# A change to a kernel

A Trainium2 kernel in raw Bass. Each change is traced through the code before it is run; then its result is given, and at the end why.

## The inputs

The reference program's inputs, by name, type and shape:

~~~text
L0_attn_hidden_states: float32 [16, 256, 128]
L0_attn_Wq: float32 [128, 1024]
L0_attn_Wkv: float32 [128, 2048]
L0_attn_Wo: float32 [1024, 128]
L0_attn_bo: float32 [128]
L0_ffn_signatures_raw: float32 [64, 128]
L0_ffn_knot_values: float32 [8]
L0_ffn_temperature: float32 [1]
L0_ffn_compress_w1: float32 [128, 32]
L0_ffn_compress_b1: float32 [32]
L0_ffn_compress_w2: float32 [32, 2]
L0_ffn_compress_b2: float32 [2]
L0_ffn_spline_w1: float32 [64, 2, 16]
L0_ffn_spline_b1: float32 [64, 16]
L0_ffn_spline_w2: float32 [64, 16, 1]
L0_ffn_spline_b2: float32 [64, 1]
L0_ffn_directions: float32 [64, 128]
L0_ffn_norm_gamma: float32 [128]
L0_ffn_norm_beta: float32 [128]
L0_ffn_output_scale: float32 [1]
L1_attn_wq_lin: float32 [128, 128]
L1_attn_bq_lin: float32 [128]
L1_attn_wk_lin: float32 [128, 128]
L1_attn_bk_lin: float32 [128]
L1_attn_wv_lin: float32 [128, 128]
L1_attn_bv_lin: float32 [128]
L1_attn_wq_loc: float32 [128, 128]
L1_attn_bq_loc: float32 [128]
L1_attn_wk_loc: float32 [128, 128]
L1_attn_bk_loc: float32 [128]
L1_attn_wv_loc: float32 [128, 128]
L1_attn_bv_loc: float32 [128]
L1_attn_wo: float32 [128, 128]
L1_attn_bo: float32 [128]
L1_attn_wg1: float32 [384, 128]
L1_attn_bg1: float32 [128]
L1_attn_wg2: float32 [128, 128]
L1_attn_bg2: float32 [128]
L1_attn_rel_bias: float32 [129, 16]
L1_attn_ln_g: float32 [128]
L1_attn_ln_b: float32 [128]
L1_ffn_ln_g: float32 [128]
L1_ffn_ln_b: float32 [128]
L1_ffn_Wq: float32 [128, 1024]
L1_ffn_Wk: float32 [128, 1024]
L1_ffn_Wv: float32 [128, 1024]
L1_ffn_q_scale: float32 [16, 1, 64]
L1_ffn_k_scale: float32 [16, 1, 64]
L1_ffn_Wo: float32 [1024, 128]
L1_ffn_gate_w: float32 [128, 8]
L1_ffn_gate_b: float32 [8]
L1_ffn_w1: float32 [8, 128, 512]
L1_ffn_b1: float32 [8, 512]
L1_ffn_w2: float32 [8, 512, 128]
L1_ffn_b2: float32 [8, 128]
~~~

## The kernel

This version passes the check below. Parts that the changes do not touch are left out, as marked.

~~~python
import concourse.bass as bass
from concourse import mybir
from collections import namedtuple
from contextlib import ExitStack
F32 = mybir.dt.float32
BF16 = mybir.dt.bfloat16
ALU = mybir.AluOpType
ACT = mybir.ActivationFunctionType
AX = mybir.AxisListType.X
NB, S, D = 16, 256, 128
P = 128
NT = S // P
NP = 2
TT = NP * NT
TOK = NP * S
NH, DH = 16, 64
NC = NH * DH // P
CL, TPC, KN = 8, 8, 8
TILES = CL * TPC
GRID, COMP = 16, 32
WH, WD = 16, 8
QT = 64
HALF = 32
KEY0 = [0, 32, 96, 128]
NE, FF = 8, 512
FC = FF // P
EPS = 1e-5
NEG = -1e30
CAUSAL_FILL = -1e9
TBL = 2 * GRID + GRID + GRID + 1 + D
COLS = {}
ROWS = {}
def _place(table, names):
    at = 0
    for name, n in names:
        table[name] = (at, n)
        at += n
    return at
N_COLS = _place(COLS, [("l1_g", 1), ("l1_b", 1), ("bq_lin", 1), ("bq_loc", 1), ("bk_loc", 1), ("bv_loc", 1),
                       ("bg1", 1), ("bg2", 1), ("f_g", 1), ("f_b", 1), ("cb1", 1), ("oscale", 1), ("temp", 1),
                       ("qs", NC), ("ks", NC), ("b1", NE * FC), ("headmask", WH)])
N_ROWS = _place(ROWS, [("bo0", D), ("gamma", D), ("beta", D), ("bk_lin", D), ("bv_lin", D), ("bo1", D),
                       ("f_g", D), ("f_b", D), ("gate_b", NE), ("knots", KN), ("jlo", KN - 1), ("jhi", KN - 1),
                       ("first", 8)])
ORDER = {
# ... lines 46 to 63 left out
    ("both", "tensor"):
# ... lines 65 to 67 left out
        "110101010000000000000000000001000100000000020000022000202200222222",
    ("both", "scalar"):
        "110010011111110010011111001100111111110000111100001111000011111111000011110000011110001111111111"
        "111111011110011101111101111111100000111100001111000011110000111100001111000011110000111100000111"
        "110001110100111111101111111111111110111010100111001110000000000000000000000000000000002222022222"
        "222",
    ("both", "gpsimd"):
        "000111010111100001100110011110101010111111111111101010101010011100010101010101011001000000110",
    ("both", "sync"):
        "1111101111",
    ("last", "vector"):
        "000000000000010000111111101001111100110111101001111011111111011110011000111100001110000000001101"
        "111010000111100010011110000011101110000111010000111110000001111100010111100000111000110010000000"
        "00000000000000000000000000000000000",
    ("last", "tensor"):
        "001000000010011011111001100111100101011111110011001001111100000011110010011110000111010001011100"
        "010111010100011011001001011101000111100100011111000000110010000000000000000000000000000000000000"
        "00",
    ("last", "scalar"):
        "000000000010111110011000111001111111111111000000001111000011110000111100001111000011110000111100"
        "001111000011111000001110000000000000000000000000000000000000",
    ("last", "gpsimd"):
        "000011101101110011010100110010110001101010110100000",
}
KINDS = ["first", "both", "both", "last"]
def merged(order, *programs):
    for program in programs:
        next(program, None)
    for n in order or "0" * 9999:
        next(programs[int(n)], None)
def whole_net(nc, d):
    ctx = ExitStack()
    with ctx:
        def sb(name, shape, dt=F32):
            return ctx.enter_context(nc.sbuf_tensor(name, shape, dt))
        def sem(name):
            return ctx.enter_context(nc.semaphore(name))
        cols = sb("cols", [P, N_COLS])
        rows = sb("rows", [P, N_ROWS])
        ident = sb("ident", [P, P])
        ident_bf = sb("ident_bf", [P, P], BF16)
        causal = sb("causal", [P, P], BF16)
        W0 = sb("W0", [P, 2, NH * DH])
        wv0 = sb("wv0", [P, NH * DH])
        wo0 = sb("wo0", [P, NC, D])
        router = sb("router", [P, CL + TILES])
        cw1 = sb("cw1", [P, COMP])
        cw2 = sb("cw2", [COMP + 1, 2])
        tbl = sb("tbl", [TILES, TBL])
# ... lines 117 to 122 left out
        wo2 = sb("wo2", [P, NC, D])
        gate_w = sb("gate_w", [P, NE])
        WB = 3
        wbuf = sb("wbuf", [P, 2 * WB * FF])
# ... lines 127 to 129 left out
        half_neg = sb("half_neg", [P, 32])
# ... lines 131 to 138 left out
        GQ = sb("GQ", [P, NH, S])
# ... lines 140 to 183 left out
        def part(n):
            used[0] += n
            return spare[:, used[0] - n:used[0]]
# ... lines 187 to 200 left out
        VW = sb("VW", [P, NP, 4, WH, WD + 1])
# ... lines 202 to 204 left out
        xh = sb("xh", [P, TT, D])
        xn2 = sb("xn2", [P, TT, D])
        yo = xn2
        h2T = sb("h2T", [P, TOK])
        QK = sb("QK", [P, 2, NC, S])
# ... lines 210 to 221 left out
        st2 = sb("st2", [P, TT, 6])
        mv2 = sb("mv2", [P, TT, 2])
        ve2 = sb("ve2", [P, 1, TT])
        rstd2 = sb("rstd2", [P, 1, TT])
        gl = sb("gl", [P, TT, NE])
# ... lines 227 to 229 left out
        acc = sb("acc", [P, TT, D])
# ... lines 231 to 245 left out
        ps = ctx.enter_context(nc.psum_tensor("ps", [P, 8, 512], F32))
        bank1 = [ps[:, n, :] for n in range(4)]
        bank2 = [ps[:, 4 + n, :] for n in range(4)]
        def col(name, n=0, w=1):
            at = COLS[name][0] + n
            return cols[:, at:at + w]
        def row(name):
            at, n = ROWS[name]
            return rows[:, at:at + n]
        def row_t(name):
            at, n = ROWS[name]
            return rows[:, at:at + n].unsqueeze(1).broadcast_to((P, TT, n))
        def tri(ap, a):
            return ap.rearrange("p (a n) -> p a n", a=a)
# ... lines 260 to 278 left out
        with nc.Block(no_gpsimd_drain=True) as block:
            @block.sync
            def _(sp):
                for dst, src in qk_loads:
                    sp.dma_start(dst, src).then_inc(w_qk, 16)
                for dst, src in small_loads:
                    sp.dma_start(dst, src).then_inc(w_small, 16)
                for dst, src in first_loads:
                    sp.dma_start(dst, src).then_inc(w_first, 16)
                for dst, src in rest_loads:
                    sp.dma_start(dst, src).then_inc(w_rest, 16)
                for dst, src in second_loads:
                    sp.dma_start(dst, src).then_inc(w_second, 16)
                sp.wait_ge(w_first, 16 * len(first_loads))
            @block.gpsimd
            def _(pool):
                for n, (ap, value) in enumerate(((half_neg[:, :], -0.5), (vlin1[:, :, 1, :], 1.0), (gel[COMP:COMP + 1, :], 1.0),
                                                 (VW[:, :, :, :, WD], 1.0), (causal[:, :], 0.0))):
                    nc.gpsimd.memset(ap, value).then_inc(setup_pool, 1)
                    pool.wait_ge(setup_pool, n + 1)
                nc.gpsimd.affine_select(out=causal[:, :], in_=causal[:, :], compare_op=ALU.is_ge, fill=CAUSAL_FILL,
                                        base=0, pattern=[[-1, P]], channel_multiplier=1)
# ... lines 301 to 303 left out
                def link(ins):
                    n[0] += 1
                    ins.then_inc(setup_dve, 1)
                    dve.wait_ge(setup_dve, n[0])
# ... lines 308 to 336 left out
            def _(pe):
                pe.wait_ge(w_qk, 16 * len(qk_loads))
                pe.wait_ge(w_small, 16 * len(small_loads))
                for u in range(4):
                    for j in range(8):
                        last = nc.tensor.transpose(bank1[u][:, j * DH:(j + 1) * DH],
                                                   (wqT, wkT)[u // 2][:, 8 * (u % 2) + j, :], ident[0:DH, 0:DH])
                    last.then_inc(a_ready, 1)
            @block.scalar
            def _(act):
                for u in range(4):
                    act.wait_ge(a_ready, u + 1)
                    nc.scalar.activation(W0[:, u // 2, (u % 2) * 512:(u % 2 + 1) * 512], bank1[u], ACT.Copy,
                                         scale=(DH ** -0.5, 1.0)[u // 2]).then_inc(a_copied, 1)
                act.wait_ge(a_copied, 4)
# ... lines 352 to 370 left out
        COUNT = {}
# ... lines 372 to 473 left out
        PARTS = NB // NP + 1
        base = {}
        def kind(p):
            return 0 if p == 0 else 3 if p == PARTS - 1 else 2 if p == PARTS - 2 else 1
        def start(p):
            base.update((name, sum(COUNT[name][kind(x)] for x in range(p))) for name in names)
            return [(True, False), (True, True), (True, True), (False, True)][kind(p)]
        def order(p, engine):
            return ORDER.get((KINDS[kind(p)], engine))
        def upto(name, n=0):
            return base[name] + n
        class Chain:
            def __init__(self, eng, name):
                self.eng, self.sem, self.n = eng, s[name], upto(name)
            def __call__(self, ins):
                self.n += 1
                ins.then_inc(self.sem, 1)
                yield
                self.eng.wait_ge(self.sem, self.n)
        HP = NH // 2
        Lane = namedtuple("Lane", "tag bank QK V E ET OT nm rs ri sqn ss rn")
        def sem_of(lane, name):
            return s[name + lane.tag]
# ... lines 497 to 499 left out
        second_b = Lane("1", bank1, QK_b, V0, E2_b, ET2_b, OT2_b, nm0, rs0, ri0, sqn_b, ss_b, rn_b)
        def first_sync(sp, next_pair, both):
            if next_pair > PARTS - 2:
                return
            yield
            sp.wait_ge(s["xb_ready"], upto("xb_ready", 1))
            sp.wait_ge(s["proj1"], upto("proj1", 12))
            if not both:
                sp.wait_ge(s["proj2"], upto("proj2", 12))
            sp.dma_start(xT[:, :, :], d["xT"][next_pair, :, :, :])\
                .then_inc(s["x_next"], 16)
            sp.dma_start(xr[:, :, :], d["xr"][next_pair, :, :, :])\
                .then_inc(s["x_next"], 16)
        def first_proj(pe, bank, b, u):
            if u < 8:
                for j in range(2):
                    last = nc.tensor.matmul(bank[:, j * S:(j + 1) * S], W0[:, j, u * P:(u + 1) * P], xT[:, b, :],
                                            start=True, stop=True)
            else:
                t, c = divmod(u - 8, 2)
                last = nc.tensor.matmul(bank, xT[:, b, t * P:(t + 1) * P], wv0[:, c * 512:(c + 1) * 512],
                                        start=True, stop=True)
            return last
        def first_to(L, u):
            if u < 8:
                return L.QK[:, u, :, :]
            t, c = divmod(u - 8, 2)
            return L.V[:, t, c * 512:(c + 1) * 512]
        def first_from(bank, u):
            return tri(bank, 2) if u < 8 else bank
# ... lines 530 to 581 left out
        def first_pe(pe, both):
# ... lines 583 to 648 left out
            def window_weights_T(V):
                pe.wait_ge(s["w_exp"], upto("w_exp", V + 1))
                if V:
                    pe.wait_ge(s["w_et"], upto("w_et", V))
                else:
                    pe.wait_ge(s["vm_ready"], upto("vm_ready", NP))
                for hd in range(4):
                    last = nc.tensor.transpose(bank1[2][:, hd * P:(hd + 1) * P], Sw[:, V % 4, hd, :], ident[:, :])
                last.then_inc(s["w_tr"], 1)
            WU = 8 * NP
# ... lines 659 to 731 left out
        def weights0_T(pe, L, n, g):
            pe.wait_ge(sem_of(L, "norm"), upto("norm" + L.tag, NH * n + g + 1))
            if g >= 1:
                et_wait(pe, L, n, g - 1)
            for k in range(2):
                for t in range(NT):
                    last = nc.tensor.transpose(L.bank[2][:, k * S + t * P:k * S + (t + 1) * P],
                                               L.E[:, g % 4, t, k * P:(k + 1) * P], ident[:, :])
            last.then_inc(sem_of(L, "w_trn"), 1)
        def gate_hidden(b):
            pe = nc.tensor
            pe.wait_ge(s["winT_ready"], upto("winT_ready", b + 1))
            for j, r in enumerate((linT, winT, hT[:, :])):
                last = nc.tensor.matmul(bank1[b][:, 0:S], wg1[:, j, :], r[:, b * S:(b + 1) * S],
                                        start=(j == 0), stop=(j == 2))
            last.then_inc(s["g1_done"], 1)
        def spare_work(pe, bank, n):
            for _ in range(n):
                nc.tensor.matmul(tri(bank, 4), ident_bf[:, :], ident_bf[:, :].unsqueeze(1).broadcast_to((P, 4, P)),
                                 start=True, stop=True)
        def window_T(b):
            nc.tensor.wait_ge(s["w_scaled"], upto("w_scaled", b + 1))
            for t in range(NT):
                last = nc.tensor.transpose(bank1[3][:, t * P:(t + 1) * P], win[:, t, :], ident[:, :])
            last.then_inc(s["win_tr"], 1)
        def et_wait(eng, L, n, g):
            eng.wait_ge(sem_of(L, "et_dve" if g % 2 else "et_act"), upto(("et_dve" if g % 2 else "et_act") + L.tag, 8 * n + g // 2 + 1))
        def transposed(bank, src):
            for t in range(TT):
                last = nc.tensor.transpose(bank[:, t * P:(t + 1) * P], src[:, t, :], ident[:, :])
            return last
        def out_proj(bank, OT, wo):
            for t in range(NT):
                for c in range(NC):
                    last = nc.tensor.matmul(bank[:, t * P:(t + 1) * P], OT[:, c, t * P:(t + 1) * P], wo[:, c, :],
                                            start=(c == 0), stop=(c == NC - 1))
            return last
        def first_heads_act(act, L, b, n, m):
# ... lines 770 to 777 left out
            for u in range(HP + 1):
                for i in range(2):
# ... lines 780 to 790 left out
                    if i == 0 and 1 <= u <= HP:
# ... lines 792 to 795 left out
                        nc.scalar.activation(L.ET[:, g % 4, :, :], tri(L.bank[2], 2), ACT.Copy)\
                            .then_inc(sem_of(L, "et_act"), 1)
        def first_act(act, both):
            if both:
                yield from first_heads_act(act, first_a, 0, 0, None)
# ... lines 801 to 840 left out
            def window_exp(V):
                act.wait_ge(s["w_max"], upto("w_max", V + 1))
                for hd in range(4):
                    ins = nc.scalar.activation(Sw[:, V % 4, hd, :], Sw[:, V % 4, hd, :], ACT.Exp,
                                               bias=nmw[:, V % 4, hd:hd + 1])
                ins.then_inc(s["w_exp"], 1)
            def window_copy(V):
                act.wait_ge(s["w_tr"], upto("w_tr", V + 1))
                if V >= 4:
                    act.wait_ge(s["w_av"], upto("w_av", V - 3))
                nc.scalar.activation(ETw[:, 4 * (V % 4):4 * (V % 4) + 4, :], tri(bank1[2], 4), ACT.Copy)\
                    .then_inc(s["w_et"], 1)
# ... lines 853 to 865 left out
        def layer_norm(link, dve, src, outs, half, k):
            st, mv, ve, rstd = (st1, mv1, ve1, rstd1) if half == 1 else (st2, mv2, ve2, rstd2)
            yield
            for t in range(TT):
                ins = nc.vector.bn_stats(st[:, t, :], src[:, t, :])
            yield from link(ins)
            for t in range(TT):
                ins = nc.vector.bn_aggr(mv[:, t, :], st[:, t, :])
            yield from link(ins)
            for n in range(len(outs)):
                ins = nc.vector.tensor_scalar(ve[:, n, :], mv[:, :, 1], (1.0, 1.0 + EPS)[n], (EPS, EPS * EPS)[n],
                                              ALU.mult, ALU.add)
            ins.then_inc(s[f"ve{half}_ready"], 1)
            yield
            dve.wait_ge(s[f"rstd{half}_ready"], upto(f"rstd{half}_ready", k + 1))
            if half == 2 and k == 0 and upto("y_stored"):
                dve.wait_ge(s["y_stored"], upto("y_stored"))
            last = []
            for n, dst in reversed(list(enumerate(outs))):
                for t in range(TT):
                    ins = nc.vector.tensor_scalar(dst[:, t, :], src[:, t, :], mv[:, t, 0:1], rstd[:, n, t:t + 1],
                                                  ALU.subtract, ALU.mult)
                last.insert(0, ins)
            return last
        def rstd_step(pool, half, k, n=1):
            ve, rstd = (ve1, rstd1) if half == 1 else (ve2, rstd2)
            yield
            pool.wait_ge(s[f"ve{half}_ready"], upto(f"ve{half}_ready", k + 1))
            nc.gpsimd.tensor_tensor(rstd[:, 0:n, :], ve[:, 0:n, :], tri(half_neg[:, 0:n * TT], n), ALU.pow)\
                .then_inc(s[f"rstd{half}_ready"], 1)
# ... lines 896 to 912 left out
        def first_max(link, hot_):
            b = (P, TT, 8)
            yield from link(nc.vector.tensor_reduce(gmax[:, :], gates[:, :, :], AX, ALU.max))
            yield from link(nc.vector.tensor_tensor(gates[:, :, :], gates[:, :, :], gmax[:, :].unsqueeze(2).broadcast_to(b), ALU.is_ge))
            yield from link(nc.vector.tensor_tensor(gates[:, :, :], gates[:, :, :], row_t("first"), ALU.mult))
            yield from link(nc.vector.tensor_reduce(gmax[:, :], gates[:, :, :], AX, ALU.max))
            return nc.vector.tensor_tensor(hot_[:, :, :], gates[:, :, :], gmax[:, :].unsqueeze(2).broadcast_to(b), ALU.is_equal)
# ... lines 920 to 959 left out
        def first_dve(dve, both):
# ... lines 961 to 1004 left out
            G = GRID
            def bc(ap):
                return ap.broadcast_to((P, TT, G))
# ... lines 1008 to 1055 left out
            def scaled(b):
                dve.wait_ge(s["w_av"], upto("w_av", 8 * (b + 1)))
                out = bank1[3][:, 0:NT * WH * (WD + 1)].rearrange("p (h n) -> p h n", n=WD + 1)
                nc.vector.reciprocal(rsw[:, b, :], out[:, :, WD]).then_inc(s["w_sum"], 1)
                dve.wait_ge(s["w_sum"], upto("w_sum", b + 1))
                if b:
                    dve.wait_ge(s["win_tr"], upto("win_tr", b))
                nc.vector.tensor_tensor(win[:, :, :].rearrange("p t (h n) -> p (t h) n", n=WD),
                                        out[:, :, 0:WD],
                                        rsw[:, b, :].unsqueeze(2).broadcast_to((P, NT * WH, WD)), ALU.mult)\
                    .then_inc(s["w_scaled"], 1)
            def win_biased(b):
                dve.wait_ge(s["win_tr"], upto("win_tr", b + 1))
                nc.vector.tensor_scalar(winT[:, b * S:(b + 1) * S], bank1[3][:, 0:S], col("bv_loc"), None, ALU.add)\
                    .then_inc(s["winT_ready"], 1)
            for v in range(4 * NP):
                for i in range(2):
                    yield
                    V = 2 * v + i
# ... lines 1075 to 1119 left out
            if both:
                dve.wait_ge(s["x3_taken"], upto("x3_taken", 1))
                dve.wait_ge(s["tr2"], upto("tr2", 1))
            (yield from layer_norm(link, dve, y1, [x3, xn3], 1, 3))[0].then_inc(s["x3_ready"], 1)
        def first_heads_pool(pool, L, b, n):
            for g in range(NH):
                yield
                pool.wait_ge(sem_of(L, "ri"), upto("ri" + L.tag, NH * n + g + 1))
                nc.gpsimd.tensor_tensor(L.E[:, g % 4, :, :], L.E[:, g % 4, :, :],
                                        L.ri[:, g, :].unsqueeze(2).broadcast_to((P, NT, S)), ALU.mult)\
                    .then_inc(sem_of(L, "norm"), 1)
        def first_pool(pool, both):
            yield
            if both:
                pool.wait_ge(s["x_next"], upto("x_next"))
                pool.wait_ge(s["dve1"], upto("dve1"))
            nc.gpsimd.tensor_tensor(xb[:, :, :], xr[:, :, :], row_t("bo0"), ALU.add).then_inc(s["xb_ready"], 1)
            if both:
                yield from first_heads_pool(pool, first_a, 0, 0)
# ... lines 1139 to 1143 left out
            pool.wait_ge(s["x1_ready"], upto("x1_ready", 1))
            nc.gpsimd.tensor_tensor(xb[:, :, :], x1[:, :, :], row_t("beta"), ALU.add).then_inc(s["x1b_ready"], 1)
            yield from rstd_step(pool, 1, 1)
            yield from rstd_step(pool, 1, 2, 2)
            yield
            pool.wait_ge(s["x2_ready"], upto("x2_ready", 1))
            nc.gpsimd.tensor_tensor(xb[:, :, :], x2[:, :, :], x2[:, :, :], ALU.add).then_inc(s["x2b_ready"], 1)
            pool.wait_ge(s["x2b_ready"], upto("x2b_ready", 1))
            nc.gpsimd.tensor_tensor(xb[:, :, :], xb[:, :, :], row_t("bo1"), ALU.add).then_inc(s["x2b_ready"], 1)
            pool.wait_ge(s["qloc_ready"], upto("qloc_ready", 1))
            for b in range(NP):
# ... lines 1155 to 1162 left out
        def ahead_pe(pe, p):
            for u in range(12 if p < PARTS - 2 else 0):
                yield
                if u == 0:
                    pe.wait_ge(s["x_next"], upto("x_next", 32))
                    if p:
                        pe.wait_ge(s["out_used"], upto("out_used", NE + 1))
                    else:
                        pe.wait_ge(s["y1_ready"], upto("y1_ready", NP))
                if u >= 3:
                    pe.wait_ge(s["pre_copied"], upto("pre_copied", u - 2))
                first_proj(pe, bank2[u % 3], 0, u).then_inc(s["pre_proj"], 1)
        def ahead_act(act, p):
            for u in range(12 if p < PARTS - 2 else 0):
                yield
                act.wait_ge(s["pre_proj"], upto("pre_proj", u + 1))
                if u == 0:
                    act.wait_ge(s["w_sc"], upto("w_sc", 8 * NP))
                    act.wait_ge(s["w_av"], upto("w_av", 8 * NP))
                nc.scalar.activation(first_to(first_a, u), first_from(bank2[u % 3], u), ACT.Copy)\
                    .then_inc(s["pre_copied"], 1)
        QKU = [(half, kind, t) for half in range(2) for kind in range(2) for t in range(NT)]
# ... lines 1185 to 1263 left out
        def second_pe(pe, both):
# ... lines 1265 to 1268 left out
            else:
                pe.wait_ge(s["out_used"], upto("out_used"))
            transposed(bank2[2], xn3).then_inc(s["tr2"], 1)
            pe.wait_ge(s["hT2_ready"], upto("hT2_ready", 1))
            if both:
# ... lines 1274 to 1280 left out
            pe.wait_ge(s["o2_ready"], upto("o2_ready", 1))
            transposed(bank2[2], xn2).then_inc(s["o2_tr"], 1)
            pe.wait_ge(s["o2T_ready"], upto("o2T_ready", 1))
            for t in range(TT):
# ... lines 1285 to 1287 left out
            for e in range(NE + 1):
                for f in range(FC):
                    yield
                    u = FC * e + f
                    if e < NE:
                        if f == 0:
                            pe.wait_ge(s[f"w_e{e % WB}"], upto(f"w_e{e % WB}", 32 * (e // WB + 1)))
                        if u >= 2:
                            pe.wait_ge(s["hid_ready"], upto("hid_ready", u - 1))
                        nc.tensor.matmul(bank2[u % 2], w1[:, e % WB, f * P:(f + 1) * P], h2T[:, :],
                                         start=True, stop=True).then_inc(s["hid_done"], 1)
                    if u == 1:
                        pe.wait_ge(s["gate_ready"], upto("gate_ready", 1))
                        for t in range(TT):
                            last = nc.tensor.transpose(bank2[2][0:NE, t * P:(t + 1) * P], gl[:, t, :], ident[:, :])
                        last.then_inc(s["gate_tr"], 1)
                        pe.wait_ge(s["gateT_ready"], upto("gateT_ready", 1))
                        for t in range(TT):
                            last = nc.tensor.matmul(bank2[3][:, t * P:(t + 1) * P], gateT[:, t * P:(t + 1) * P],
                                                    b2[:, :], start=True, stop=True)
                        last.then_inc(s["out_done"], 1)
                    if e >= 1:
                        x, t = e - 1, f
                        if t == 0:
                            pe.wait_ge(s["hid_ready"], upto("hid_ready", FC * (x + 1)))
                            if x >= 1:
                                pe.wait_ge(s["out_used"], upto("out_used", x))
                        for c in range(FC):
                            last = nc.tensor.matmul(bank2[2 + x % 2][:, t * P:(t + 1) * P],
                                                    hid[:, x % 2, c, t * P:(t + 1) * P], w2[:, x % WB, c, :],
                                                    start=(c == 0), stop=(c == FC - 1))
                        if t == TT - 1:
                            last.then_inc(s["out_done"], 1)
        def weights_T(pe, L, n, g):
            pe.wait_ge(sem_of(L, "norm"), upto("norm" + L.tag, NH * n + g + 1))
            if g >= 1:
                et_wait(pe, L, n, g - 1)
            for j in range(3):
                last = nc.tensor.transpose(L.bank[2][:, j * P:(j + 1) * P], L.E[:, g % 4, j * P:(j + 1) * P], ident[:, :])
            last.then_inc(sem_of(L, "w_trn"), 1)
        def v2_bank(L, u):
            return L.bank[(0, 1, 3, 2)[u]]
        def v2_wait(eng, L, n, u):
            eng.wait_ge(sem_of(L, "v_dve" if u % 2 else "v_act"), upto(("v_dve" if u % 2 else "v_act") + L.tag, 2 * n + u // 2 + 1))
        def qk_bank(L, u):
            return L.bank[(0, 1, 3)[u % 3]]
        def qk_wait(eng, L, n, v):
            kind = QKU[v][1]
            done = sum(1 for x in QKU[:v + 1] if x[1] == kind)
            eng.wait_ge(sem_of(L, "k_copied" if kind else "q_copied"), upto(("k_copied" if kind else "q_copied") + L.tag, 4 * n + done))
        def second_heads_act(act, L, b, n):
            for u in range(0, 4, 2):
# ... lines 1340 to 1358 left out
            for u in range(HP + 1):
                for i in range(2):
# ... lines 1361 to 1371 left out
                    if i == 0 and 1 <= u <= HP:
# ... lines 1373 to 1376 left out
                        nc.scalar.activation(L.ET[:, g % 4, :], L.bank[2][:, 0:384], ACT.Copy)\
                            .then_inc(sem_of(L, "et_act"), 1)
        def second_act(act, both):
            yield
            act.wait_ge(s["x3_ready"], upto("x3_ready"))
            if upto("y_ready"):
                act.wait_ge(s["y_ready"], upto("y_ready"))
            nc.scalar.activation(xh[:, :, :], x3[:, :, :], ACT.Copy).then_inc(s["x3_taken"], 1)
            yield
            act.wait_ge(s["tr2"], upto("tr2", 1))
# ... lines 1387 to 1398 left out
            act.wait_ge(s["gl_ready"], upto("gl_ready", 1))
            nc.scalar.activation(gl[:, :, :], gl[:, :, :], ACT.Exp).then_inc(s["gexp_done"], 1)
            for e in range(NE):
                for f in range(FC):
# ... lines 1403 to 1405 left out
                    if f == 0 and e >= 2:
                        act.wait_ge(s["out_done"], upto("out_done", e))
                    nc.scalar.activation(hid[:, e % 2, f, :], bank2[u % 2], ACT.Gelu_apprx_tanh,
                                         bias=col("b1", e * FC + f)).then_inc(s["hid_ready"], 1)
        def second_heads_dve(dve, L, b, n):
# ... lines 1411 to 1439 left out
            for u in range(HP + 2):
                yield
                if u < HP:
                    dve.wait_ge(sem_of(L, "sc"), upto("sc" + L.tag, HP * n + u + 1))
                    first_bank = 4 if L.bank is bank2 else 0
                    for t in range(NT):
                        ins = nc.vector.tensor_reduce(L.nm[:, 2 * u:2 * u + 2, t],
# ... lines 1447 to 1452 left out
                        h = 2 * u + i
                        dve.wait_ge(sem_of(L, "exp"), upto("exp" + L.tag, 2 * (NH * n + h + 1)))
                        nc.vector.reciprocal(L.ri[:, h, :], L.rs[:, h, :]).then_inc(sem_of(L, "ri"), 1)
                yield
                if u >= 2:
                    dve.wait_ge(sem_of(L, "av"), upto("av" + L.tag, HP * n + u - 1))
                    nc.vector.tensor_copy(L.OT[:, u - 2, :], L.bank[3][:, 0:S]).then_inc(sem_of(L, "ot"), 1)
                yield
                if 1 <= u <= HP:
                    g = 2 * u - 1
                    dve.wait_ge(sem_of(L, "w_trn"), upto("w_trn" + L.tag, NH * n + g + 1))
                    if u >= 3:
                        dve.wait_ge(sem_of(L, "av"), upto("av" + L.tag, HP * n + u - 2))
                    nc.vector.tensor_copy(L.ET[:, g % 4, :], L.bank[2][:, 0:384]).then_inc(sem_of(L, "et_dve"), 1)
            yield
            dve.wait_ge(sem_of(L, "wo_done"), upto("wo_done" + L.tag, n + 1))
            nc.vector.tensor_copy(acc[:, b * NT:(b + 1) * NT, :], tri(L.bank[0][:, 0:S], 2))\
                .then_inc(s["acc_ready"], 1)
        def second_dve(dve, both):
            link = Chain(dve, "dve2")
            if both:
                yield from second_heads_dve(dve, second_a, 0, 0)
                yield from second_heads_dve(dve, second_a, 1, 1)
                dve.wait_ge(s["acc_ready"], upto("acc_ready", NP))
            else:
                yield from second_heads_dve(dve, second_a, 0, 0)
                yield
                dve.wait_ge(s["acc_ready"], upto("acc_ready", NP))
            (yield from layer_norm(link, dve, acc, [xn2], 2, 0))[0].then_inc(s["o2_ready"], 1)
            yield
            b = (P, TT, NE)
            dve.wait_ge(s["gate_done"], upto("gate_done", 1))
            yield from link(nc.vector.tensor_tensor(gl[:, :, :], tri(bank2[3][:, 0:TT * NE], TT), row_t("gate_b"), ALU.add))
            yield from link(nc.vector.tensor_reduce(gm[:, :], gl[:, :, :], AX, ALU.max))
            nc.vector.tensor_tensor(gl[:, :, :], gl[:, :, :], gm[:, :].unsqueeze(2).broadcast_to(b), ALU.subtract)\
                .then_inc(s["gl_ready"], 1)
            yield
            dve.wait_ge(s["gexp_done"], upto("gexp_done", 1))
            yield from link(nc.vector.tensor_reduce(gs[:, :], gl[:, :, :], AX, ALU.add))
            yield from link(nc.vector.reciprocal(gs[:, :], gs[:, :]))
            nc.vector.tensor_tensor(gl[:, :, :], gl[:, :, :], gs[:, :].unsqueeze(2).broadcast_to(b), ALU.mult)\
                .then_inc(s["gate_ready"], 1)
            yield
            dve.wait_ge(s["gate_tr"], upto("gate_tr", 1))
            nc.vector.tensor_copy(gateT[:, :], bank2[2][0:NE, :]).then_inc(s["gateT_ready"], 1)
            dve.wait_ge(s["out_done"], upto("out_done", 1))
            nc.vector.tensor_copy(acc[:, :, :], tri(bank2[3], TT)).then_inc(s["out_used"], 1)
            dve.wait_ge(s["out_used"], upto("out_used", 1))
            for x in range(NE):
                yield
                dve.wait_ge(s["out_done"], upto("out_done", x + 2))
                for t in range(TT):
                    ins = nc.vector.scalar_tensor_tensor(out=acc[:, t, :], in0=bank2[2 + x % 2][:, t * P:(t + 1) * P],
                                                         scalar=gl[:, t, x:x + 1], in1=acc[:, t, :],
                                                         op0=ALU.mult, op1=ALU.add)
                ins.then_inc(s["out_used"], 1)
                yield
                dve.wait_ge(s["out_used"], upto("out_used", x + 2))
            yield
            yield from link((yield from layer_norm(link, dve, acc, [xn2], 2, 1))[0])
            yield from link(nc.vector.tensor_tensor(xn2[:, :, :], xn2[:, :, :], row_t("f_g"), ALU.mult))
            yield from link(nc.vector.tensor_tensor(xn2[:, :, :], xn2[:, :, :], row_t("f_b"), ALU.add))
            dve.wait_ge(s["x3_taken"], upto("x3_taken", 1))
            yield from link(nc.vector.tensor_tensor(acc[:, :, :], xn2[:, :, :], xh[:, :, :], ALU.add))
            (yield from layer_norm(link, dve, acc, [yo], 2, 2))[0].then_inc(s["y_ready"], 1)
        def second_heads_pool(pool, L, b, n):
            for u in range(len(QKU)):
                yield
                pool.wait_ge(sem_of(L, "ss"), upto("ss" + L.tag, 8 * n + u + 1))
                nc.gpsimd.tensor_tensor(L.rn[:, u, :], L.ss[:, u, :], half_neg[:, 0:8], ALU.pow)\
                    .then_inc(sem_of(L, "rn"), 1)
            for g in range(NH):
                yield
                pool.wait_ge(sem_of(L, "ri"), upto("ri" + L.tag, NH * n + g + 1))
                for t in range(NT):
                    o = slice(t * P, t * P + (t + 1) * P)
                    ins = nc.gpsimd.tensor_tensor(L.E[:, g % 4, o], L.E[:, g % 4, o],
                                                  L.ri[:, g, t:t + 1].broadcast_to((P, (t + 1) * P)), ALU.mult)
                ins.then_inc(sem_of(L, "norm"), 1)
        def second_pool(pool, both):
            if both:
                yield from second_heads_pool(pool, second_a, 0, 0)
                yield from second_heads_pool(pool, second_a, 1, 1)
            else:
                yield from second_heads_pool(pool, second_a, 0, 0)
            yield from rstd_step(pool, 2, 0)
            yield from rstd_step(pool, 2, 1)
            yield from rstd_step(pool, 2, 2)
        def second_sync(sp, pair):
            for e in range(NE):
                yield
                if e >= WB:
                    sp.wait_ge(s["out_done"], upto("out_done", e - WB + 2))
                elif e == 0 and upto("out_done"):
                    sp.wait_ge(s["out_done"], upto("out_done"))
                elif e == 0:
                    sp.wait_ge(s["av2"], upto("av2"))
                sp.dma_start(w1[:, e % WB, :], d["w1"][:, e, :]).then_inc(s[f"w_e{e % WB}"], 16)
                sp.dma_start(w2[:, e % WB, :, :], d["w2"][:, e, :, :]).then_inc(s[f"w_e{e % WB}"], 16)
            yield
            sp.wait_ge(s["y_ready"], upto("y_ready", 1))
            sp.dma_start(d["y"][pair, :, :, :], yo[:, :, :])\
                .then_inc(s["y_stored"], 16)
        with nc.Block(no_gpsimd_drain=True) as block:
            @block.vector
            def _(dve):
                for p in range(PARTS):
                    first, second = start(p)
                    if first and second:
                        merged(order(p, "vector"), first_dve(dve, True), second_dve(dve, True))
                    elif first:
                        merged(order(p, "vector"), first_dve(dve, False), first_heads_dve(dve, first_b, 1, 0, 0))
                    else:
                        merged(order(p, "vector"), second_dve(dve, False), second_heads_dve(dve, second_b, 1, 0))
            @block.tensor
            def _(pe):
                for p in range(PARTS):
                    first, second = start(p)
                    if p == 1:
                        pe.wait_ge(w_second, 16 * len(second_loads))
                    if first and second:
                        merged(order(p, "tensor"), first_pe(pe, True), second_pe(pe, True), ahead_pe(pe, p))
                    elif first:
                        merged(order(p, "tensor"), first_pe(pe, False), first_heads_pe(pe, first_b, 1, 0, 0), ahead_pe(pe, p))
                    else:
                        merged(order(p, "tensor"), second_pe(pe, False), second_heads_pe(pe, second_b, 1, 0))
            @block.scalar
            def _(act):
                for p in range(PARTS):
                    first, second = start(p)
                    if first and second:
                        merged(order(p, "scalar"), first_act(act, True), second_act(act, True), ahead_act(act, p))
                    elif first:
                        merged(order(p, "scalar"), first_act(act, False), first_heads_act(act, first_b, 1, 0, 0), ahead_act(act, p))
                    else:
                        merged(order(p, "scalar"), second_act(act, False), second_heads_act(act, second_b, 1, 0))
            @block.gpsimd
            def _(pool):
                for p in range(PARTS):
                    first, second = start(p)
                    if first and second:
                        merged(order(p, "gpsimd"), first_pool(pool, True), second_pool(pool, True))
                    elif first:
                        merged(order(p, "gpsimd"), first_pool(pool, False), first_heads_pool(pool, first_b, 1, 0))
                    else:
                        merged(order(p, "gpsimd"), second_pool(pool, False), second_heads_pool(pool, second_b, 1, 0))
            @block.sync
            def _(sp):
                for p in range(PARTS):
                    first, second = start(p)
                    if first and second:
                        merged(order(p, "sync"), first_sync(sp, p + 1, True), second_sync(sp, p - 1))
                    elif first:
                        merged(order(p, "sync"), first_sync(sp, p + 1, False))
                    else:
                        merged(order(p, "sync"), second_sync(sp, p - 1))
                sp.wait_ge(s["y_stored"], upto("y_stored", 16))
def kernel(**inputs):
    import numpy as np
    import concourse.bacc as bacc
    from concourse.bass_utils import run_bass_kernel_spmd
    x = {k: np.asarray(v) for k, v in inputs.items()}
    f = np.float32
    X = x["L0_attn_hidden_states"]
    pad = np.zeros((NP, D, S), f)
    def by_pair(a):
        return a.reshape(-1, NP, *a.shape[1:])
    XT = by_pair(np.concatenate([X.transpose(0, 2, 1), pad])).transpose(0, 2, 1, 3)
    XR = np.concatenate([X, pad.reshape(NP, S, D)]).reshape(-1, TT, P, D).transpose(0, 2, 1, 3)
    def chunks(w):
        return w.reshape(-1, P, w.shape[-1]).transpose(1, 0, 2)
    def heads_T(w):
        return w.reshape(D, NH, DH).transpose(2, 1, 0)
    col_of = {"l1_g": x["L1_attn_ln_g"], "l1_b": x["L1_attn_ln_b"], "bq_lin": x["L1_attn_bq_lin"],
              "bq_loc": x["L1_attn_bq_loc"], "bk_loc": x["L1_attn_bk_loc"], "bv_loc": x["L1_attn_bv_loc"],
              "bg1": x["L1_attn_bg1"], "bg2": x["L1_attn_bg2"], "f_g": x["L1_ffn_ln_g"], "f_b": x["L1_ffn_ln_b"],
              "oscale": np.broadcast_to(x["L0_ffn_output_scale"], (P,)),
              "temp": np.broadcast_to(x["L0_ffn_temperature"], (P,)),
              "qs": x["L1_ffn_q_scale"].reshape(NC, P).T, "ks": x["L1_ffn_k_scale"].reshape(NC, P).T,
              "b1": x["L1_ffn_b1"].reshape(NE * FC, P).T,
              "headmask": np.where(np.arange(P)[:, None] // WD == np.arange(WH), f(WD ** -0.5), f(0))}
    cols = np.zeros((P, N_COLS), f)
# ... lines 1635 to 1674 left out
    d = {k: nc.dram_tensor("in_" + k, v.shape, F32, kind="ExternalInput").ap() for k, v in arrays.items()}
    d["y"] = nc.dram_tensor("out_y", (NB // NP, P, TT, D), F32, kind="ExternalOutput").ap()
# ... lines 1677 to 1680 left out
~~~

## The check

Each version is built for the chip and then run in the instruction-level simulator with its race detector on. The run must end, and the outputs must be finite and agree with the reference within bounds. A version can fail by a data race, a semaphore race, a deadlock, NaN or inf, wrong values, a read of memory that it has not written, or a refusal by the build. The simulator fills memory that was never written with NaN and refuses most reads of bytes that still belong to an earlier tile.

## Change 1, to the kernel above

~~~diff
--- before.py
+++ after.py
@@ -95,6 +95,9 @@
         next(program, None)
     for n in order or "0" * 9999:
         next(programs[int(n)], None)
+    for program in programs:
+        for _ in program:
+            pass
 def whole_net(nc, d):
     ctx = ExitStack()
     with ctx:
@@ -1313,11 +1316,13 @@
                             if x >= 1:
                                 pe.wait_ge(s["out_used"], upto("out_used", x))
                         for c in range(FC):
-                            last = nc.tensor.matmul(bank2[2 + x % 2][:, t * P:(t + 1) * P],
+                            last = nc.tensor.matmul(out_bank(x, t, both)[:, t * P:(t + 1) * P],
                                                     hid[:, x % 2, c, t * P:(t + 1) * P], w2[:, x % WB, c, :],
                                                     start=(c == 0), stop=(c == FC - 1))
-                        if t == TT - 1:
+                        if t == TT - 1 or t == TT // 2 - 1 and x == NE - 1 and not both:
                             last.then_inc(s["out_done"], 1)
+        def out_bank(x, t, both):
+            return bank1[0] if x == NE - 1 and t >= TT // 2 and not both else bank2[2 + x % 2]
         def weights_T(pe, L, n, g):
             pe.wait_ge(sem_of(L, "norm"), upto("norm" + L.tag, NH * n + g + 1))
             if g >= 1:
@@ -1468,6 +1473,56 @@
             dve.wait_ge(sem_of(L, "wo_done"), upto("wo_done" + L.tag, n + 1))
             nc.vector.tensor_copy(acc[:, b * NT:(b + 1) * NT, :], tri(L.bank[0][:, 0:S], 2))\
                 .then_inc(s["acc_ready"], 1)
+        HT = TT // 2
+        def closing_dve(dve, link):
+            def tiles(h):
+                return range(HT * h, HT * (h + 1))
+            def add_expert(h):
+                dve.wait_ge(s["out_done"], upto("out_done", NE + 1 + h))
+                for t in tiles(h):
+                    ins = nc.vector.scalar_tensor_tensor(out=acc[:, t, :], in0=out_bank(NE - 1, t, False)[:, t * P:(t + 1) * P],
+                                                         scalar=gl[:, t, NE - 1:NE], in1=acc[:, t, :],
+                                                         op0=ALU.mult, op1=ALU.add)
+                yield from link(ins)
+            def moments(h):
+                for t in tiles(h):
+                    ins = nc.vector.bn_stats(st2[:, t, :], acc[:, t, :])
+                yield from link(ins)
+                for t in tiles(h):
+                    ins = nc.vector.bn_aggr(mv2[:, t, :], st2[:, t, :])
+                yield from link(ins)
+                nc.vector.tensor_scalar(ve2[:, 0, HT * h:HT * (h + 1)], mv2[:, HT * h:HT * (h + 1), 1], 1.0, EPS,
+                                        ALU.mult, ALU.add).then_inc(s["ve2_ready"], 1)
+            def centred(h):
+                for t in tiles(h):
+                    ins = nc.vector.scalar_tensor_tensor(out=xn2[:, t, :], in0=acc[:, t, :], scalar=mv2[:, t, 0:1],
+                                                         in1=row("f_g"), op0=ALU.subtract, op1=ALU.mult)
+                yield from link(ins)
+            def residual(h):
+                dve.wait_ge(s["rstd2_ready"], upto("rstd2_ready", 2 + h))
+                for t in tiles(h):
+                    ins = nc.vector.scalar_tensor_tensor(out=acc[:, t, :], in0=xn2[:, t, :], scalar=rstd2[:, 0, t:t + 1],
+                                                         in1=xh[:, t, :], op0=ALU.mult, op1=ALU.add)
+                yield from link(ins)
+            def result(h):
+                dve.wait_ge(s["rstd2_ready"], upto("rstd2_ready", 4 + h))
+                for t in tiles(h):
+                    ins = nc.vector.tensor_scalar(yo[:, t, :], acc[:, t, :], mv2[:, t, 0:1], rstd2[:, 0, t:t + 1],
+                                                  ALU.subtract, ALU.mult)
+                ins.then_inc(s["y_ready"], 1)
+            yield from add_expert(0)
+            yield from moments(0)
+            yield from add_expert(1)
+            yield from centred(0)
+            yield from moments(1)
+            dve.wait_ge(s["x3_taken"], upto("x3_taken", 2))
+            yield from residual(0)
+            yield from moments(0)
+            yield from centred(1)
+            yield from residual(1)
+            yield from moments(1)
+            result(0)
+            result(1)
         def second_dve(dve, both):
             link = Chain(dve, "dve2")
             if both:
@@ -1498,7 +1553,7 @@
             dve.wait_ge(s["out_done"], upto("out_done", 1))
             nc.vector.tensor_copy(acc[:, :, :], tri(bank2[3], TT)).then_inc(s["out_used"], 1)
             dve.wait_ge(s["out_used"], upto("out_used", 1))
-            for x in range(NE):
+            for x in range(NE if both else NE - 1):
                 yield
                 dve.wait_ge(s["out_done"], upto("out_done", x + 2))
                 for t in range(TT):
@@ -1508,6 +1563,9 @@
                 ins.then_inc(s["out_used"], 1)
                 yield
                 dve.wait_ge(s["out_used"], upto("out_used", x + 2))
+            if not both:
+                yield from closing_dve(dve, link)
+                return
             yield
             yield from link((yield from layer_norm(link, dve, acc, [xn2], 2, 1))[0])
             yield from link(nc.vector.tensor_tensor(xn2[:, :, :], xn2[:, :, :], row_t("f_g"), ALU.mult))
@@ -1536,6 +1594,15 @@
             else:
                 yield from second_heads_pool(pool, second_a, 0, 0)
             yield from rstd_step(pool, 2, 0)
+            if not both:
+                pool.wait_ge(s["x3_taken"], upto("x3_taken", 1))
+                nc.gpsimd.tensor_tensor(xh[:, :, :], xh[:, :, :], row_t("f_b"), ALU.add).then_inc(s["x3_taken"], 1)
+                for k in range(2 * NP):
+                    h = k % 2
+                    pool.wait_ge(s["ve2_ready"], upto("ve2_ready", 2 + k))
+                    nc.gpsimd.tensor_tensor(rstd2[:, 0, HT * h:HT * (h + 1)], ve2[:, 0, HT * h:HT * (h + 1)],
+                                            half_neg[:, 0:HT], ALU.pow).then_inc(s["rstd2_ready"], 1)
+                return
             yield from rstd_step(pool, 2, 1)
             yield from rstd_step(pool, 2, 2)
         def second_sync(sp, pair):
@@ -1550,6 +1617,12 @@
                 sp.dma_start(w1[:, e % WB, :], d["w1"][:, e, :]).then_inc(s[f"w_e{e % WB}"], 16)
                 sp.dma_start(w2[:, e % WB, :, :], d["w2"][:, e, :, :]).then_inc(s[f"w_e{e % WB}"], 16)
             yield
+            if pair == PARTS - 2:
+                for h in range(2):
+                    sp.wait_ge(s["y_ready"], upto("y_ready", h + 1))
+                    sp.dma_start(d["y"][pair, :, HT * h:HT * (h + 1), :], yo[:, HT * h:HT * (h + 1), :])\
+                        .then_inc(s["y_stored"], 16)
+                return
             sp.wait_ge(s["y_ready"], upto("y_ready", 1))
             sp.dma_start(d["y"][pair, :, :, :], yo[:, :, :])\
                 .then_inc(s["y_stored"], 16)
@@ -1606,7 +1679,7 @@
                         merged(order(p, "sync"), first_sync(sp, p + 1, False))
                     else:
                         merged(order(p, "sync"), second_sync(sp, p - 1))
-                sp.wait_ge(s["y_stored"], upto("y_stored", 16))
+                sp.wait_ge(s["y_stored"], upto("y_stored", 32))
 def kernel(**inputs):
     import numpy as np
     import concourse.bacc as bacc
~~~

### Trace

1. The hunks, in order.
- `merged`: drains every generator after the order string ends, on all engines and parts.
- `second_pe` expert loop: destination becomes `out_bank(x, t, both)`; an extra `out_done` increment at x=7, t=1 when `not both`.
- `out_bank`: `bank1[0]` for x=7, t≥2 in the last part, else `bank2[2 + x % 2]`.
- `closing_dve`: last expert and two layer norms in halves of HT=2 tiles; touches acc, st2, mv2, ve2, xn2/yo, xh, rstd2; semaphores out_done, ve2_ready, rstd2_ready, x3_taken, y_ready, dve2.
- `second_dve`: expert loop runs x=0..6 in the last part, then `closing_dve`.
- `second_pool`: in the last part adds f_b into xh, then four half-size pow steps.
- `second_sync`: pair 7 is stored in two halves.
- Final wait on `y_stored` goes from 16 to 32.

2. Constants: NT=2, TT=4, HT=2, FC=4, PARTS=9. The last part is p=8, `second_sync(sp, 7)`, and `PARTS - 2` = 7, so the new store branch runs exactly there. At p=7 the pair is 6 and the old branch runs. `base` sums `COUNT` over parts x<p, so the changed counts of part 8 enter no base. The filling of `COUNT` and `calibrate` are left out.

3. The drain. Does it emit new instructions in earlier parts? A generator that `ORDER` left with unemitted instructions would have lost a semaphore increment or an output in the passing version; exhausted generators yield nothing. In ("last","vector") the trailing zeros advance `second_dve`; any leftover steps would come from the drain, program 0 first. Lane b (program 1) must be finished by then: `dve.wait_ge(s["acc_ready"], upto("acc_ready", NP))` precedes the experts in program 0, and lane b's last instruction is its `acc_ready` copy. That places lane b wholly before the changed region.

4. `out_done` in the last part. Gate-bias matmuls give 1. Expert x=0 gives 2, x=3 gives 5, x=6 gives 8. For x=7, `and` binds tighter than `or`: t=1 gives 9, t=3 gives 10. `add_expert(0)` waits `NE + 1` = 9, `add_expert(1)` waits 10. ACT waits at most 7 (e=7); SP waits `e - WB + 2` ≤ 6. All increments ride on matmuls; the Trainium skill, PSUM page, states that matmuls start and complete in program order and that the increment must sit on the producing matmul, which it does.

5. PSUM bank 7 (`bank2[3]`), x=7, t=0,1: columns 0:256. Prior reader is DVE expert x=5. PE waits `out_used` ≥ x = 7 at t=0: the acc copy gives 1, x=0 gives 2, x=5 gives 7. DVE reaches 8 at x=6, so 7 is reachable. After count 9 DVE reads bank 7 while PE writes t=2,3; those go to bank 0, columns 256:512. In round e=8 no hidden matmuls are issued. Different banks, no collision.

6. PSUM bank 0 (`bank1[0]`). In the last part lane `second_b` owns bank1. Is its last access ordered before the x=7 write? Its DVE read is `tensor_copy(acc[...], tri(L.bank[0][:, 0:S], 2))` with `acc_ready`; DVE waits `acc_ready` ≥ NP, later increments `o2_ready`, and PE waits `o2_ready` before the experts. ACT's earlier reads of bank 0 in lane b are partly left out; they feed the chain ending in `wo_done`, which DVE waits on before that copy. Each tile's group has `start=(c == 0)` and finishes before the next starts, so clearing the bank's bits at t=3 leaves t=2's data readable. `add_expert(1)` reads `out_bank(7, t, False)[:, 256:512]`, the bytes just written, after count 10.

7. DVE read-after-write. The Trainium skill, VectorE page, warns that same-engine read-after-write needs a semaphore. `add_expert(0)` reads acc after `wait_ge(out_used, x + 2)` = 8. Each `link` increments on the last instruction and waits. Tracing: moments(0) links bn_stats and bn_aggr before the ve2 op. centred(0) reads mv2[0:2] after that link. residual(0) reads xn2[0:2] linked by centred(0). The second moments(0) overwrites mv2[0:2], whose readers were the unlinked ve2 op and centred(0); the ve2 op is covered by `rstd2_ready` ≥ 2 via Pool. centred(1) reads mv2[2:4] from the first moments(1); the second moments(1) overwrites it after centred(1)'s link, and the first moments(1)'s ve2 op is covered by residual(1)'s wait on `rstd2_ready` ≥ 3. Every pair has a wait between.

8. ve2/rstd2 handshake. `ve2_ready`: norm k=0 gives 1, then moments give 2 (h0), 3 (h1), 4 (h0), 5 (h1). Pool k=0..3 waits 2,3,4,5 with h=0,1,0,1 and raises `rstd2_ready` to 2,3,4,5. DVE waits 2, 3, 4, 5. Overwrites: ve2 h0 second write follows `rstd2_ready` ≥ 2; ve2 h1 second follows ≥ 3. Pool rewrites rstd h0 at k=2 after ve count 4, issued after residual(0)'s link; k=3 likewise after residual(1). First ve2 write follows norm 0's wait on `rstd2_ready` ≥ 1. Pool k=0 overwrites rstd2 read by norm 0's output ops, which completed before `o2_ready` and the expert chain. Each count has a single incrementer and the next increment depends on the prior wait or is cumulative. No cycle: Pool needs only ve counts that DVE emits before its matching waits.

9. `x3_taken`: does a second incrementing engine make a wait ambiguous? ACT's copy gives 1; Pool waits 1, then increments to 2, so the two are ordered. DVE waits 2, reachable only with both. The other printed waiter is in `first_dve`, `if both`, not in part 8. The earlier reader of xh (part 7) is ordered by ACT's `y_ready` wait. Pool on SBUF with a broadcast row matches `xb` ops with `row_t`; rows were loaded long before. `half_neg[:, 0:2]` against `ve2[:, 0, 0:2]` is [P,2] on both sides.

10. Values. Old: LN(acc)·g + b + xh, then LN. New: xn2=(acc−mean)·g; acc=xn2·rstd+(xh+b); then (acc−mean)·rstd. Identical up to rounding; ve = var+EPS as for n=0. `scalar_tensor_tensor` has one PSUM input at most; all operands start at partition 0; `row("f_g")` is [P,D] like `acc[:, t, :]`.

11. xn2/yo aliasing. centred writes xn2 after PE's transpose read (`o2_tr`, before the gate chain). result(0) writes yo[0:2] after residual(0) read it; result(1) after residual(1). Both read mv2 linked by the final moments. The DMA of half 0 reads yo[:, 0:2] while result(1) writes yo[:, 2:4]: disjoint bytes. The part 7 store was waited at norm k=0 through `upto("y_stored")`.

12. Stores. `y_ready` 1 and 2 come from DVE only. Two DMAs share `y_stored`; the Trainium skill, DMA page, warns that a partial count on a shared semaphore proves nothing, but the only wait in part 8 beyond base is 32, the full sum. The DVE wait at base precedes both DMAs, since they depend on `y_ready`. DRAM halves are disjoint and together cover `y[7]`.

13. No fault was found in the printed lines. The riskiest new access is the PE write to `bank1[0]` that lane b used, closed by `dve.wait_ge(s["acc_ready"], upto("acc_ready", NP))` followed by PE's `o2_ready` wait; next is the shared `x3_taken`, closed by Pool's wait for 1. The version is expected to pass.

Verdict before the run: it passes the check (chance of passing: 82 in 100).

### Result

The version passed the check. It also gave the right result on a Trainium2 chip.

## Why change 1 passed

A near version failed with a data race:

~~~text
PsumBankConflict: PSUM bank conflict (core 0): DVE READ(ps) and the earlier PE WRITE(ps) both use PSUM bank 7, partitions 0-31, and nothing orders them: the earlier instruction is PE instruction #9776 and engine DVE is only synchronized with PE instructions through #9768.
Prior Instruction I-21594 :  PE Matmult out=[dt.float32@ps_set+3968:[[4096, 128], [1, 128]]] in=[dt.float32@wbuf_set+2432:[[3072, 128], [1, 128]], dt.float32@QK_set+3968:[[4096, 128], [1, 128]]] start_tensor_calc=False stop_tensor_calc=True tile_size=(128, 128) tile_position=(0, 0)  update:S[out_done]++1
[cut]
~~~

From that version to this one:

~~~diff
--- before.py
+++ after.py
@@ -1317,9 +1317,11 @@
                                 pe.wait_ge(s["out_used"], upto("out_used", x))
                         for c in range(FC):
-                            last = nc.tensor.matmul(bank2[2 + x % 2][:, t * P:(t + 1) * P],
+                            last = nc.tensor.matmul(out_bank(x, t, both)[:, t * P:(t + 1) * P],
                                                     hid[:, x % 2, c, t * P:(t + 1) * P], w2[:, x % WB, c, :],
                                                     start=(c == 0), stop=(c == FC - 1))
                         if t == TT - 1 or t == TT // 2 - 1 and x == NE - 1 and not both:
                             last.then_inc(s["out_done"], 1)
+        def out_bank(x, t, both):
+            return bank1[0] if x == NE - 1 and t >= TT // 2 and not both else bank2[2 + x % 2]
         def weights_T(pe, L, n, g):
             pe.wait_ge(sem_of(L, "norm"), upto("norm" + L.tag, NH * n + g + 1))
@@ -1479,5 +1481,5 @@
                 dve.wait_ge(s["out_done"], upto("out_done", NE + 1 + h))
                 for t in tiles(h):
-                    ins = nc.vector.scalar_tensor_tensor(out=acc[:, t, :], in0=bank2[2 + (NE - 1) % 2][:, t * P:(t + 1) * P],
+                    ins = nc.vector.scalar_tensor_tensor(out=acc[:, t, :], in0=out_bank(NE - 1, t, False)[:, t * P:(t + 1) * P],
                                                          scalar=gl[:, t, NE - 1:NE], in1=acc[:, t, :],
                                                          op0=ALU.mult, op1=ALU.add)
~~~

The easiest break was the last expert (x=7) in the last part. The early `out_done` increment at t=1 (count 9) releases `add_expert(0)` to read `bank2[3]`, PSUM bank 7, columns 0:256, while PE still has the groups for t=2 and t=3 to write.

In the near version those groups went to `bank2[2 + x % 2]`, also bank 7, and nothing ordered them against the DVE read. The message shows this: DVE is synchronized with PE through #9768, while I-21594, PE instruction #9776, comes eight matmuls later (two tiles of FC=4). It writes at offset 3968 = 7·512 + 384, the t=3 columns, and carries the `out_done` update. The DVE instruction is cut from the message and is likely the first `scalar_tensor_tensor` of `add_expert(0)`.

The rule comes from the Trainium skill, "PSUM — Partial Sum Buffer": two engines on one bank and quadrant collide even at different columns. The message agrees.

`out_bank` keeps it right with `bank1[0] if x == NE - 1 and t >= TT // 2 and not both`. Bank 0 is read only after count 10, and lane b's use of it ends before `acc_ready` and `o2_ready`. In the original kernel the same matmul line was safe because an expert raised `out_done` only at `t == TT - 1`.

The trace in hindsight. Step 5 decided it: it set the DVE read of bank 7 after count 9 against the t=2,3 writes and found them in bank 0, the pair on which the near version failed. Step 9 is wrong that `first_dve` holds the only other printed waiter on `x3_taken`: `second_dve` also has `dve.wait_ge(s["x3_taken"], upto("x3_taken", 1))`, but in the last part it returns before that line, so the conclusion stands.

The values of `base` in step 2 rest on the left-out filling of `COUNT`. Step 3 inferred without the left-out programs that the drain emits nothing new in earlier parts. Step 6 rested on left-out lines for ACT's reads of bank 0 in lane b. The clean race check and the right result on the chip show that these three did no harm in this version. Step 13 ranked the reuse of `bank1[0]` as riskiest; the near version points to the overlap on bank 7.

To carry over. When a semaphore increment is added partway through the matmuls that fill a PSUM bank so that a reader can start on half of it, check which bank the remaining matmuls write. Disjoint columns of the same bank and quadrant do not separate PE from DVE.
